# A change to a kernel

A Trainium2 kernel in Tile. Each change is traced through the code before it is run; then its result is given, and at the end why.

## The inputs

From the reference program:

~~~python
kernel_name = 'mk_xattn_ffn_d1_seqx_r4_fa3e8d'
~~~

The reference program's inputs, by name, type and shape:

~~~text
x: float32 [8, 256, 512]
fside_S2_0: float32 [256]
ctx_2048: float32 [8, 256, 512]
L0_xattn_k: float32 [32, 512]
L0_ffn_gate_w: float32 [8, 512]
L0_ffn_shared_wg: float32 [704, 512]
L0_ffn_shared_wu: float32 [704, 512]
L0_ffn_shared_wd: float32 [512, 704]
L0_ffn_exp_wg: float32 [8, 352, 512]
L0_ffn_exp_wu: float32 [8, 352, 512]
L0_ffn_exp_wd: float32 [8, 512, 352]
~~~

## The kernel

This version passes the check below. Parts that the changes do not touch are left out, as marked.

~~~python
from contextlib import ExitStack
import concourse.bass as bass
import concourse.tile as tile
from concourse import mybir
from concourse.masks import make_identity
from concourse._compat import with_exitstack
F32 = mybir.dt.float32
I32 = mybir.dt.int32
AF = mybir.ActivationFunctionType
ALU = mybir.AluOpType
AX = mybir.AxisListType
PE = mybir.EngineType.PE
P = 128
B, D, L = 8, 256, 512
NH = 8
H = D // NH
NT = 16
R = D // NT
NTOK = NT * P
NLB = L // P
NCHUNK = 4
TPC = NT // NCHUNK
TC = TPC * P
NEXP = 8
FF = 352
F_TILES = [(0, 128), (128, 128), (256, 96)]
SFF = 2 * FF
NSF = 6
LAST = SFF % P
HT = TC // 2
NGU = 2 * NLB * FF
NWD = len(F_TILES) * L
Q = 32
NQ = P // Q
HALVES = 2 * NTOK // P
CPE = NTOK // P
SQUARES = (7, 8, 9, 11, 12, 13, 14)
NFIX = 2
NPURE, NPAIR, NFOUR, NCOND = 25, 4, 4, 32
NFIXED = NFIX * NEXP
NDYN = NPURE - NFIXED
FIXED_ENDS = 2 + 2 * NFIX
NMIX = NPAIR + NFOUR
NSURE, NHALF = NPURE + NMIX, NMIX + NCOND
NBLK = NPURE + NHALF
OWN = [e for n in range(2) for e in range(n, NEXP, 2)]
OWN_ROWS = [P - Q if e % 2 else P // 2 for e in range(NEXP)]
SURE_ENDS = 2 * NDYN + NPAIR
FOURS = 1000
HP = P // 2
SIN, SOUT = (0, 0, 1, 1), (0, 1, 1, 0)
BIN, BOUT = (1, 3, 0, 2), (0, 2, 1, 3)
STRAIGHT, TURNED = (6, 7, 4, 5, 3, 2, 5, 4), (2, 3)
TZ = [(d, d - 1) for d in STRAIGHT] + [(d - 1, d) for d in TURNED] + [(1, 0), (0, 1)]
NTZ = len(TZ) * HP
TZ_AT = {(0, 3): 0, (1, 3): 2, (0, 1): 4, (1, 2): 4, (0, 2): 6, (2, 3): 8}
TZ_10, TZ_01 = 10, 11
H9 = 10
EPS = 1e-5
CTXBUFS, TZBUFS = 4, 3
WARM, FILL = 5, 1
LATE = 2
SCALE = 2.5
# ... lines 64 to 78 left out
):
    nc = tc.nc
    V, G, A, T, S = nc.vector, nc.gpsimd, nc.scalar, nc.tensor, nc.sync
    ctx.enter_context(tc.manual_schedule())
    PS = bass.MemoryType.PSUM
    def pool(name, bufs=1, stack=ctx, **kw):
        return stack.enter_context(tc.tile_pool(name=name, bufs=bufs, **kw))
# ... lines 86 to 97 left out
    def load_tile(t):
        if t < NT:
            x1[t] = cvp.tile([P, L], F32, tag="x1", name=f"x1_{t}")
            S.dma_start(out=x1[t], in_=xv[t])
            ctxT[t] = cvp.tile([P, NLB + 2, B, R], F32, tag="ctx", name=f"ctxT_{t}", bufs=CTXBUFS)
            S.dma_start(out=ctxT[t], in_=cT[t])
    def load_residual(t):
        if 0 <= t < NT:
            x2[t] = shp.tile([P, L], F32, tag="x2", name=f"x2_{t}", bufs=9)
            S.dma_start(out=x2[t], in_=x[t])
    def load_toeplitz(h):
        if h < H:
            tzs[h] = cvp.tile([P, NTZ], F32, tag="tz", name=f"tz_{h}", bufs=TZBUFS)
            S.dma_start(out=tzs[h], in_=toep[h])
# ... lines 112 to 115 left out
    ones = const.tile([P, P], F32, name="ones")
    G.memset(ones, 1.0)
    A.activation(const.tile([P, 1], F32, name="table_first"), ones[:, :1], AF.Sqrt)
    filler = rows.tile([P, 2 * P], F32, tag="xg", name="filler")
    G.memset(filler, 0.0)
    ident = kept.tile([P, P], F32, name="ident")
    make_identity(nc, ident)
    skip_sb = const.tile([P, D], F32, name="skip_sb")
    S.dma_start(out=skip_sb, in_=skip.partition_broadcast(P))
    gw_sb = const.tile([P, NLB, 32], F32, name="gw_sb")
    G.memset(gw_sb, 0.0)
    S.dma_start(out=gw_sb[:, :, :NEXP], in_=gwT.rearrange("(k p) e -> p k e", p=P))
    load_tile(2)
    rank = const.tile([P, NEXP], F32, name="rank")
    base = const.tile([P, NEXP], F32, name="base")
# ... lines 131 to 133 left out
    upper = const.tile([P, P], F32, name="upper")
# ... lines 135 to 144 left out
    def iota(name, n, step, mult, base=0, dtype=F32):
        t = const.tile([P, n], dtype, name=name)
        G.iota(
            t,
            pattern=[[step, n]],
            base=base,
            channel_multiplier=mult,
            allow_small_or_imprecise_dtypes=True,
        )
        return t
    tokoff = iota("tokoff", NT, P, 1, base=-NTOK)
    lane = iota("lane", 1, 0, 1)
    place = const.tile([P, NEXP], F32, name="place")
    G.tensor_copy(place, base)
    xn_d = dram.tile([NTOK + 2 * P, L], F32, name="xn_d")
    xv_d = [dram.tile([P, L], F32, name=f"xv_d{t}") for t in range(NT)]
    cv_d = {t: dram.tile([P, L], F32, name=f"cv_d{t}") for t in SQUARES}
    NCOL = NEXP * CPE
    table = dram.tile([P * NCOL, 2], F32, name="table")
    zero = rows.tile([P, L], F32, tag="xg", name="zero")
    G.memset(zero, 0.0)
    S.dma_start(out=table.rearrange("(p c) f -> p (c f)", p=P), in_=zero[:, : 2 * NCOL])
    for at in (slice(NTOK, NTOK + P), slice(NTOK + P, NTOK + 2 * P)):
        S.dma_start(out=xn_d[at, :], in_=zero)
        S.dma_start(out=out[at, :], in_=zero)
    entries = const.tile([P, NCHUNK, TPC, 2, 2], F32, name="entries")
    masks = []
    for n in range(2):
# ... lines 173 to 175 left out
        masks.append(const.tile([P, 2 * TPC + 1, NEXP], F32, name=f"mask{n}"))
        G.memset(masks[n], 0.0)
    wshd = held.tile([P, NSF, L], F32, name="wshd")
    wT = cvp.tile([P, NLB, 2, HT], F32, tag="wT", name="wT", bufs=1)
    wst_d = [dram.tile([P, 14 * P], F32, name=f"wst_d{ft}") for ft in range(NSF - 1)]
    raw, ups = {}, {}
    def raw_load(ft):
        if ft < 2:
            ups[ft] = shp.tile([P, 14, P], F32, tag="wst", name=f"wst_0_{ft}", bufs=2)
            raw[ft] = ups[ft].rearrange("p n m -> p (n m)")
        else:
            own, tag, n = (held, "hT", NSF * TC) if ft % 2 == 0 else (shp, "tb", 4 * TC)
            raw[ft] = own.tile([P, n], F32, tag=tag, name=f"raw_{ft}")[:, : 14 * P]
        S.dma_start(out=raw[ft][:, : 8 * P], in_=sgu[:, ft * 8 * P : (ft + 1) * 8 * P])
    def raw_sums(ft):
        def q(n):
            return raw[ft][:, n * 2 * P : (n + 1) * 2 * P]
        G.tensor_tensor(q(4), q(2), q(3), ALU.add)
        G.tensor_tensor(q(2), q(0), q(2), ALU.subtract)
        G.tensor_tensor(q(5), q(4), q(0), ALU.subtract)
        G.tensor_tensor(q(6), q(1), q(5), ALU.subtract)
    def raw_store(ft):
        S.dma_start(out=wst_d[ft], in_=raw.pop(ft))
    def load_up(n):
        c, ft = divmod(n, NSF)
        last = c == NCHUNK - 1
        if last and ft == 3:
            w = []
            for b0 in range(0, 14, NLB):
                part = rows.tile([P, NLB, P], F32, tag="xg", name=f"wst_{c}_{ft}_{b0}")
# ... lines 206 to 213 left out
        if last and ft == 2:
            flat = shp.tile([P, NLB * TC], F32, tag="xfT", name=f"wst_{c}_{ft}", bufs=2)
            w = flat[:, : 14 * P].rearrange("p (n m) -> p n m", m=P)
        elif last and ft == NSF - 1:
            flat = shp.tile([P, L], F32, tag="x2", name=f"wst_{c}_{ft}", bufs=9)
            w = flat.rearrange("p (n m) -> p n m", m=P)
        else:
            w = shp.tile([P, 14, P], F32, tag="wst", name=f"wst_{c}_{ft}", bufs=2)
# ... lines 222 to 227 left out
    def load_shared():
        S.dma_start(
            out=wshd[:, : NSF - 1], in_=sd[: (NSF - 1) * P].rearrange("(t p) d -> p t d", p=P)
        )
        for half in range(2):
            S.dma_start(
                out=wshd[half * LAST : (half + 1) * LAST, NSF - 1], in_=sd[(NSF - 1) * P :]
            )
    def shared_sums(parts, wT=wT):
        b11, b12 = [wshd[:, 0:2, n : n + HT] for n in (0, HT)]
        b21, b22 = [wshd[:, 2:4, n : n + HT] for n in (0, HT)]
        t1, t2, t3, t4 = [wT[:, n] for n in range(NLB)]
        if 0 in parts:
            G.tensor_tensor(t1, b12, b11, ALU.subtract)
            G.tensor_tensor(t2, b22, t1, ALU.subtract)
        if 1 in parts:
            G.tensor_tensor(t4, b21, t2, ALU.subtract)
            G.tensor_tensor(t3, b22, b12, ALU.subtract)
    def stats(mv, n, src):
        st = small.tile([P, V.BN_STATS_DIM], F32, tag="st", name=f"st{n}")
        V.bn_stats(st, src)
        V.bn_aggr(mv, st)
    eps = const.tile([P, 1], F32, name="eps")
    G.memset(eps, EPS)
    def root(n, var, scale):
        r = small.tile([P, 1], F32, tag="rstd", name=f"rstd{n}", bufs=3)
        A.activation(r, var, AF.Sqrt, scale=scale, bias=eps)
        return r
    def sums_of(src, scratch, n):
        mean = small.tile([P, 1], F32, tag="mean", name=f"mean{n}")
        var = small.tile([P, 1], F32, tag="var", name=f"var{n}")
        A.activation(scratch, src, AF.Identity, accum_out=mean)
        A.mul(mean, mean, -1.0 / L)
        A.activation(scratch, src, AF.Square, bias=mean, accum_out=var)
        return mean, var
    def bias(n, mean, r, sign):
        nb = small.tile([P, 1], F32, tag="nb", name=f"nb{n}", bufs=3)
        V.tensor_scalar(nb, mean, r, sign, ALU.mult, ALU.mult)
        return nb
    def rstd_of(mv, n):
        r = root(n, mv[:, 1:2], 1.0)
        V.reciprocal(r, r)
        nb = small.tile([P, 1], F32, tag="nb", name=f"nb{n}", bufs=3)
        V.scalar_tensor_tensor(nb, mv[:, 0:1], -1.0, r, ALU.mult, ALU.mult)
        return r, nb
    def normed(xn, src, rb):
        A.activation(xn, src, AF.Identity, scale=rb[0], bias=rb[1])
    def transposed(dst, src, n):
        pt = ps_tp.tile([P, NLB, P], F32, tag="tp", name=f"pt{n}")
        for k in range(NLB):
            T.transpose(pt[:, k, :], src[:, k * P : (k + 1) * P], ident)
        A.copy(dst, pt)
    vT, convT, xfT, xn1, xn2 = {}, {}, {}, {}, {}
    def make_first_vT():
        vT[0] = cvp.tile([P, NLB, B, R], F32, tag="vT", name="vT_0", bufs=2)
        xn = xn1.pop(0)
        own = ps_tp.tile([P, NLB, P], F32, tag="tp", name="ptv_own")
        pt = ps_tp.tile([P, NLB, P], F32, tag="tp", name="ptv_0")
# ... lines 286 to 289 left out
        kvs[0] = cvp.tile([P, NLB, B, NH, NH], F32, tag="kv", name="kv_0")
# ... lines 291 to 294 left out
    def make_vT(t):
        vT[t] = cvp.tile([P, NLB, B, R], F32, tag="vT", name=f"vT_{t}", bufs=2)
        transposed(vT[t].rearrange("p k b r -> p k (b r)"), xn1.pop(t), f"v_{t}")
    xq = {}
    def quarters(key, rows_d):
        own, tag = (rows, "xT") if key == ("f", NT - 2) else (cvp, "xq")
        xq[key] = own.tile([P, NQ, P], F32, tag=tag, name=f"xq_{key[0]}{key[1]}", bufs=3)
        for q in range(NQ):
            S.dma_start(
                out=xq[key][q * Q : (q + 1) * Q],
                in_=rows_d[:, q * P : (q + 1) * P].rearrange("(c b) m -> b c m", b=Q),
            )
    def squares_T(dst, key):
        V.transpose(
            dst.rearrange("p k (c b) -> p c k b", b=Q),
            xq.pop(key).rearrange("p c (k a) -> p c k a", a=Q),
        )
    ahead = {}
    def first_sums(t):
        if t >= NT:
            return
        xn1[t] = cvp.tile([P, NQ, NLB, Q], F32, tag="xn1", name=f"xn1_{t}", bufs=2)
        ahead[t] = sums_of(x1[t], xn1[t].rearrange("p s k a -> p (s k a)"), f"1_{t}")
    def first_root(t):
        mean, var = ahead[t]
        ahead[t] = mean, root(f"1_{t}", var, 1.0 / L)
    def first_bias(t):
        mean, r = ahead.pop(t)
        V.reciprocal(r, r)
        rb = r, bias(f"1_{t}", mean, r, 1.0)
        ahead[t] = rb
    def first_norm(t):
        rb = ahead.pop(t)
        xn = xn1.pop(t)
        normed(xn, x1.pop(t).rearrange("p (k s a) -> p s k a", s=NQ, a=Q), rb)
        A.dma_start(out=xv_d[t], in_=xn.rearrange("p s k a -> p (s k a)"))
    def square_vT(t):
        vT[t] = cvp.tile([P, NLB, B, R], F32, tag="vT", name=f"vT_{t}", bufs=2)
        squares_T(vT[t].rearrange("p k b r -> p k (b r)"), ("v", t))
    def second_norm(t, rb):
        own, tag, n = (rows, "xg", 4) if t == NT - 1 else (cvp, "xn2", 2)
        xn = own.tile([P, L], F32, tag=tag, name=f"xn2_{t}", bufs=n)
        normed(xn, x2[t], rb)
        if t < NT - 1:
            A.dma_start(out=xn_d[t * P : (t + 1) * P, :], in_=xn)
            return
        xn2[t] = rows.tile([P, NLB, NQ, Q], F32, tag="xg", name="xn2_kqa")
        A.copy(xn2[t], xn.rearrange("p (q k a) -> p k q a", q=NQ, a=Q))
        S.dma_start(out=xn_d[t * P : (t + 1) * P, :], in_=xn)
    def xfT_of(t):
        c, i = divmod(t, TPC)
        if i == 0:
            xfT[c] = shp.tile([P, NLB, TPC, P], F32, tag="xfT", name=f"xfT_{c}", bufs=2)
        return xfT[c][:, :, i, :]
    def square_xfT(t):
        squares_T(xfT_of(t), ("f", t))
    def make_xfT(t):
        transposed(xfT_of(t), xn2.pop(t).rearrange("p k q a -> p (k q a)"), f"f_{t}")
    kvs, kss, boths = {}, {}, {}
    def head_cols(h):
        t, hh = divmod(h, 2)
        return t, slice(hh * NH, (hh + 1) * NH)
    def multiply(engine, h, at, v):
        t, cols = head_cols(h)
        engine.tensor_tensor(
            kvs[h][:, at],
            v[:, :, cols].unsqueeze(2).to_broadcast([P, B, NH, NH]),
            ctxT[t][:, at, :, cols].unsqueeze(3).to_broadcast([P, B, NH, NH]),
            ALU.mult,
        )
    def make_kv(h):
        if h >= H:
            return
        if h > 0:
            kvs[h] = cvp.tile([P, NLB, B, NH, NH], F32, tag="kv", name=f"kv_{h}")
# ... lines 370 to 372 left out
        if h >= H9:
            ks = rows.tile([P, L], F32, tag="xg", name=f"ks_{h}")
            flat = kv.rearrange("p k b j i -> p k (b j i)")
            G.tensor_tensor(ks, flat[:, BIN.index(0)], flat[:, BIN.index(1)], ALU.add)
            td = cvp.tile([P, 2, P], F32, tag="td", name=f"td_{h}", bufs=2)
# ... lines 378 to 380 left out
    def conv_products(h, between=None):
        kv, tz = kvs.pop(h).rearrange("p k b j i -> p k (b j i)"), tzs.pop(h)
        nine = h >= H9
        if nine:
            ks, td = kss.pop(h)
            same = ps_tp.tile([P, L], F32, tag="tp", name=f"same_{h}")
        pss = {
            n: ps_acc.tile([P, 2, B, NH, NH], F32, tag="acc", name=f"cv_{h}_{n}")
# ... lines 389 to 396 left out
        left = [list(n) for n in total]
        def product(lb, w, x, cols=whole):
            here = [n for n in range(2) if cols.start <= n * HP < cols.stop]
            first = left[lb][here[0]] == total[lb][here[0]]
            for n in here:
                left[lb][n] -= 1
            return T.matmul(
                banks[lb][cols],
                lhsT=w,
                rhs=x,
                start=first,
                stop=all(left[lb][n] == 0 for n in here),
            )
        def of(at, n=2, rows=whole):
            return tz[rows, at * HP : (at + n) * HP]
        def diagonal():
            def corner(lb, same_in, same_out):
                n = SIN[lb] if same_in else 1 - SIN[lb]
                at = TZ_01 if (n == 0) == (same_in == same_out) else TZ_10
                cols = half[SOUT[lb] if same_out else 1 - SOUT[lb]]
                return product(lb, of(at, 1, half[n]), kv[half[n], BIN.index(lb)], cols)
# ... lines 418 to 421 left out
            tc.add_manual_dep(
# ... lines 423 to 433 left out
        else:
            order = [(0, 1), (2, 3)]
            T.matmul(same, lhsT=of(TZ_AT[0, 2]), rhs=ks, start=True, stop=True)
            again, turned = [
                rows.tile([P, L], F32, tag="xg", name=f"{name}_{h}") for name in ("same", "turned")
# ... lines 439 to 456 left out
    def weigh(h, n, ps):
        t, cols = head_cols(h)
        if t not in convT:
            own, tag = (rows, "picked") if t == NT - 1 else (cvp, "conv")
            convT[t] = own.tile([P, NLB, B, R], F32, tag=tag, name=f"convT_{t}", bufs=2)
# ... lines 462 to 465 left out
        prod = cvp.tile([P, 2 * B, NH, NH], F32, tag="prod", name=f"prod_{h}_{n}", bufs=1)
# ... lines 467 to 480 left out
    BY_HEAD = "p k b (h i) -> p (k b h) i"
    def skip_products(h):
# ... lines 483 to 485 left out
        if t not in skips:
            own, tag, n = (rows, "picked", 2) if t == NT - 1 else (cvp, "skip", 2)
            skips[t] = own.tile([P, NLB, B, R], F32, tag=tag, name=f"skip_{t}", bufs=n)
# ... lines 489 to 494 left out
    def skip_sum(t):
        if t >= NT:
            return
        n = 2 * B * 2
        sums[t] = small.tile([P, 3 * n], F32, tag="w", name=f"w_{t}")
        V.tensor_reduce(
            sums[t][:, : 2 * n], skips[t].rearrange(BY_HEAD, i=NH), AX.X, ALU.add
        )
    def skip_turn(t):
        if t >= NT:
            return
        n = 2 * B * 2
        for half in range(2):
            A.copy(
                sums[t][half * HP : (half + 1) * HP, 2 * n :],
                sums[t][(1 - half) * HP : (2 - half) * HP, :n],
            )
    def skip_spread(t):
        if t >= NT:
            return
        G.tensor_tensor(
            skips[t].rearrange(BY_HEAD, i=NH),
            ctxT[t][:, 2:].rearrange(BY_HEAD, i=NH),
            sums.pop(t)[:, 2 * B * 2 :].unsqueeze(2).to_broadcast([P, NLB * B * 2, NH]),
            ALU.mult,
        )
    def add_skip(t):
        V.tensor_tensor(convT[t], convT[t], skips.pop(t), ALU.add)
    res = {}
    def residual_T(t):
        pt = ps_tp.tile([P, NLB, P], F32, tag="tp", name=f"ptr_{t}")
        for k in range(NLB):
            T.transpose(pt[:, k, :], convT[t][:, k].rearrange("p b r -> p (b r)"), ident)
        res[t] = pt
    def residual_squares(t):
        rt = rows.tile([P, NQ, NLB, Q], F32, tag="xT", name=f"rt_{t}", bufs=3)
# ... lines 531 to 534 left out
        S.dma_start(out=cv_d[t], in_=rt.rearrange("p j k a -> p (j k a)"))
        rd = rows.tile([P, NQ, NLB, Q], F32, tag="xT", name=f"rd_{t}", bufs=3)
# ... lines 537 to 542 left out
    def add_residual(t):
        if t not in SQUARES:
            add_residual_T(t)
            return
        V.tensor_tensor(x2[t], x2[t], res.pop(t), ALU.add)
    def add_residual_T(t):
        ps = res.pop(t).rearrange("p k (i a) -> p k i a", a=Q)
        v = x2[t].rearrange("p (i k a) -> p k i a", i=NQ, a=Q)
        V.tensor_tensor(v, v, ps, ALU.add)
    lg, plT, picks = {}, {}, {}
    scatters = []
    def route_logits(c):
        pl = ps_tp.tile([P, TC], F32, tag="tp", name=f"pl_{c}")
        for k in range(NLB):
            T.matmul(
                pl[32 * k : 32 * (k + 1)],
                lhsT=gw_sb[:, k, :],
                rhs=xfT[c][:, k].rearrange("p i t -> p (i t)"),
                start=True,
                stop=True,
            )
        lg[c] = small.tile([P, TC], F32, tag="lg", name=f"lg_{c}")
        A.copy(lg[c], pl)
    def route_T(c):
        plT[c] = ps_tp.tile([P, TPC, P], F32, tag="tp", name=f"plT_{c}")
        for i in range(TPC):
            T.transpose(plT[c][:, i, :], lg[c][:, i * P : (i + 1) * P], ident)
    shape = [P, TPC, NEXP]
    def along(t):
        return t.unsqueeze(2).to_broadcast(shape)
    def route_scores(c, between=None):
        logit = small.tile(shape, F32, tag="logit", name=f"logit_{c}")
        V.tensor_reduce(
            logit,
            plT[c].rearrange("p i (k e) -> p i e k", k=NLB)[:, :, :NEXP, :],
            AX.X,
            ALU.add,
        )
        if between:
            between()
        A.activation(plT[c][:, :, :NEXP], logit, AF.Sigmoid)
    def route_pick(c):
        def rt(name, s=shape, dtype=F32):
            return small.tile(s, dtype, tag=name, name=f"{name}_{c}")
        ps = plT.pop(c)
        def pt(n, m=NEXP):
            return ps[:, :, 32 * n : 32 * n + m]
        score, left, key = pt(0), pt(1), pt(2)
        best = rt("best", [P, TPC])
        top, sel = [], []
        for n in range(2):
            src = left if n else score
            top.append(rt(f"top{n}", [P, TPC]))
            sel.append(rt(f"sel{n}"))
# ... lines 597 to 601 left out
            if n == 0:
                V.scalar_tensor_tensor(left, sel[0], -2.0, score, ALU.mult, ALU.add)
        second, den = pt(3, 1)[:, :, 0], ps[:, :, 3 * 32 + 1]
        V.tensor_reduce(second, left, AX.X, ALU.max)
        V.tensor_tensor(den, top[0], second, ALU.add)
        V.tensor_scalar(den, den, 1e-20, 1.0 / SCALE, ALU.add, ALU.mult)
# ... lines 608 to 616 left out
    def route_ranks(c):
        _, _, mask = picks[c]
        ps = ps_tp.tile([P, TPC + 1, NEXP], F32, tag="tp", name=f"rk_{c}")
        for n in range(TPC + 1):
            T.matmul(
                ps.rearrange("p i e -> p (i e)"),
                lhsT=ones if n else upper,
                rhs=mask[:, TPC - n : 2 * TPC + 1 - n].rearrange("p i e -> p (i e)"),
                start=(n == 0),
                stop=(n == TPC),
            )
        ranks[c] = ps
    def route_places(c):
        def rt(name, s=shape, dtype=F32):
            return small.tile(s, dtype, tag=name, name=f"{name}_{c}")
        sel, entry, _ = picks.pop(c)
        ps = ranks.pop(c)
# ... lines 634 to 640 left out
        for n in range(2):
            at, to = rt("at"), rt(f"to{n}", [P, TPC], I32)
            V.tensor_tensor(at, pos, sel[n], ALU.mult)
            with nc.allow_low_precision(reason="whole numbers below 2**14"):
                V.tensor_reduce(to, at, AX.X, ALU.add)
            for i in range(TPC):
                ins = G.indirect_dma_start(
                    out=table,
                    out_offset=bass.IndirectOffsetOnAxis(ap=to[:, i : i + 1], axis=0),
                    in_=entry[:, i, n, :],
                    in_offset=None,
                    bounds_check=P * NCOL - 1,
                    oob_is_err=True,
                )
                tc.declare_no_dep(ins.ins, group="table", reason="no two rows have one place")
                tc.add_to_no_dep_group("table", ins.ins)
                scatters.append(ins)
    hTs, tbs = {}, {}
    owed = []
    def token_sums(c, engine):
        tb = tbs[c] = shp.tile([P, 4, 2, HT], F32, tag="tb", name=f"tb_{c}")
        b11, b12, b21, b22 = [
            xfT[c][:, k : k + 2].rearrange("p k i t -> p k (i t)")[:, :, n : n + HT]
            for k in (0, 2)
            for n in (0, HT)
        ]
        t1, t2, t3, t4 = [tb[:, n] for n in range(4)]
        engine.tensor_tensor(t1, b12, b11, ALU.subtract)
        engine.tensor_tensor(t2, b22, t1, ALU.subtract)
        engine.tensor_tensor(t4, b21, t2, ALU.subtract)
        engine.tensor_tensor(t3, b22, b12, ALU.subtract)
    def seven(pair, w, moving, g, u):
        b11, b21, b22, t = moving
        first, second = slice(0, HT), slice(HT, TC)
        p11, p12, p21, p22 = [pair[:, n, at] for n in range(2) for at in (first, second)]
        products, copied = {0: [], 1: []}, {0: [], 1: []}
        def free_of(ins, others):
            for other in others:
                tc.declare_no_dep(ins.ins, other.ins, reason="it is of the other bank")
        def product(bank, ps, a, x, start=False):
            for k in range(2):
                ins = T.matmul(
                    ps,
                    lhsT=w[2 * a + k],
                    rhs=x[:, k],
                    start=start and k == 0,
                    stop=k == 1,
                    skip_group_check=True,
                )
                free_of(ins, copied[1 - bank])
                products[bank].append(ins)
        def copy(bank, to, ps):
            ins = A.copy(to, ps)
            free_of(ins, products[1 - bank])
            copied[bank].append(ins)
        def front():
            product(1, p22, 0, b11, True)
            yield
            product(0, p12, 4, t[:, 0], True)
            yield
        def front_copies():
            copy(1, g[:, first], p22)
            copy(0, u[:, second], p12)
        def back():
# ... lines 705 to 714 left out
            yield
            copy(1, u[:, first], p22)
        return front, front_copies, back, free_of, products, copied
    begun = {}
    def begin_seven(c, ft):
# ... lines 720 to 723 left out
        if ft == 0:
            hTs[c] = held.tile([P, NSF, TC], F32, tag="hT", name=f"hT_{c}")
        pair = ps_acc.tile([P, 2, TC], F32, tag="acc", name=f"gu_{c}_{ft}")
        g = shp.tile([P, TC], F32, tag="g", name=f"g_{c}_{ft}", bufs=2)
        u = hTs[c][:, ft, :]
        def rhs(k, at):
            return xfT[c][:, k : k + 2].rearrange("p k i t -> p k (i t)")[:, :, at]
        first, second = slice(0, HT), slice(HT, TC)
        moving = rhs(0, first), rhs(2, first), rhs(2, second), tbs[c]
        front, front_copies, back, free_of, products, copied = seven(pair, w, moving, g, u)
        def gate():
            ask(n)
            ins = V.tensor_tensor(pair[:, 0], pair[:, 0], g, ALU.add)
            free_of(ins, products[1] + copied[1][-1:])
            silu = A.activation(g, pair[:, 0], AF.Silu)
            count_on()
            def up(parts=(0, 1)):
                if 0 in parts:
                    ins = V.tensor_tensor(pair[:, 1], pair[:, 1], u, ALU.add)
                    free_of(ins, [silu])
                    count_on()
                if 1 in parts:
                    V.tensor_tensor(u, pair[:, 1], g, ALU.mult)
                    count_on()
            return up
        return front, front_copies, back, gate
    def is_seven(c, ft):
        return ft < NSF - 1
    def seven_step(c, ft):
        at = up_step, c, ft
        if at not in begun:
            begun[at] = begin_seven(c, ft)
            yield from begun[at][0]()
            begun[at][1]()
        _, _, back, gate = begun.pop(at)
        yield from back()
        owed.append(gate)
    counts_left = []
    def count_on():
        for rest in counts_left:
            next(rest, None)
    asks, held_back = [], [False]
    def ask(n):
        if held_back[0]:
            asks.append(n)
        else:
            load_next(n)
    def ask_held():
        held_back[0] = False
        while asks:
            load_next(asks.pop(0))
    def load_next(n):
        most = (NCHUNK - 1) * NSF - 1
        ahead = {most: (n + 2, n + 3, n + 6, n + 4), most + 1: (n + 4,)}
        for m in ahead.get(n, (n + 2,) if n < most else ()):
            load_up(m)
    def up_step(c, ft):
# ... lines 781 to 786 left out
        g = ps_acc.tile([P, 2, TC], F32, tag="acc", name=f"gu_{c}_{ft}")[:, 0]
# ... lines 788 to 792 left out
        sg = shp.tile([P, TC], F32, tag="g", name=f"sg_{c}_{ft}", bufs=2)
        alone = c == NCHUNK - 2
        A.activation(sg[:w], g[:w], AF.Sigmoid if alone else AF.Silu)
        def rest():
            load_next(n)
            if alone:
                V.tensor_tensor(sg[:w], sg[:w], g[:w], ALU.mult)
            for half in range(2):
                V.tensor_tensor(
                    by_half(hTs[c][half * w : (half + 1) * w, ft], half),
                    by_half(sg[:w], half),
                    by_half(u, half),
                    ALU.mult,
                )
        owed.append(rest)
    def by_half(a, half):
        return a.rearrange("p (i h t) -> p i h t", h=2, t=P)[:, :, half]
    pair, both = [], []
    def down_step(c, i):
        settle()
        t = c * TPC + i
        if i % 2 == 0:
            both.append(ps_acc.tile([P, 2, L], F32, tag="acc", name=f"dn_{t}"))
        ps = both[-1][:, i % 2]
        for ft in range(NSF - 1):
# ... lines 818 to 826 left out
        if i % 2 == 0:
            return
        for half, (tt, pp) in enumerate(pair):
            at = slice(half * LAST, (half + 1) * LAST)
            j = tt - c * TPC
# ... lines 832 to 841 left out
        def rest():
            for tt, pp in ready:
                V.tensor_tensor(x2[tt], pp, x2[tt], ALU.add)
                (A if tt >= NT - TPC else S).dma_start(
                    out=out[tt * P : (tt + 1) * P, :], in_=x2[tt]
                )
        owed.append(rest)
    down_sums, late_wT = {}, []
    def make_down_sums(c, i, engine=G, to=None):
        h = hTs[c]
        a, b = [slice((i + n) * P, (i + n + 1) * P) for n in range(2)]
        if to is None:
            s = xfT[c].rearrange("p k i t -> p (k i t)")[:, i * 3 * P :]
            to = [s[:, n * 2 * P : (n + 1) * 2 * P] for n in range(3)]
# ... lines 856 to 863 left out
    def begin_down(c, i):
        h, tt = hTs[c], c * TPC + i
        acc = ps_acc.tile([P, 2, L], F32, tag="acc", name=f"dn_{tt}")
        own, tag = (rows, "picked") if c == NCHUNK - 2 else (shp, "g")
        g, u = [own.tile([P, L], F32, tag=tag, name=f"dg_{tt}_{n}", bufs=2) for n in range(2)]
        first, second = slice(0, HT), slice(HT, L)
        sums = wT if c < NCHUNK - 2 else late_wT[0]
        moving = wshd[:, 0:2, first], wshd[:, 2:4, first], wshd[:, 2:4, second], sums
        front, front_copies, back, free_of, products, copied = seven(
            acc, down_sums.pop((c, i)), moving, g, u
        )
        return front, front_copies, back, (acc, g, u, free_of, copied)
    def down_seven(c, i):
        settle()
        at = down_seven, c, i
        if at not in begun:
# ... lines 880 to 882 left out
        _, _, back, (acc, g, u, free_of, copied) = begun.pop(at)
# ... lines 884 to 908 left out
        def rest():
            for n, part in enumerate((g, u)):
                t = tt + n
                V.tensor_tensor(acc[:, n], acc[:, n], part, ALU.add)
                V.tensor_tensor(x2[t], acc[:, n], x2[t], ALU.add)
                (A if t >= NT - TPC else S).dma_start(
                    out=out[t * P : (t + 1) * P, :], in_=x2[t]
                )
        owed.append(rest)
    def is_begun(f, *a):
        return f is down_seven or f is up_step and is_seven(*a)
# ... lines 920 to 931 left out
    def settle_first():
        later = [f() for f in owed]
        owed.clear()
        return [f for f in later if f]
    def settle():
        for f in settle_first():
            f()
    def g(name, s, dtype=F32):
        return const.tile(s, dtype, name=name)
    def block_experts():
        V.tensor_tensor(place, place, beyond, ALU.subtract)
        counts = small.tile([P, TC], F32, tag="lg", name="counts")
# ... lines 944 to 952 left out
        V.tensor_reduce(nblk, full, AX.X, ALU.add)
        left = g("left", [P, NEXP])
        V.scalar_tensor_tensor(left, nblk, -float(P), place, ALU.mult, ALU.add)
        V.tensor_scalar(halves, left, float(Q), None, ALU.is_gt)
        both_kinds = g("both_kinds", [P, NEXP])
        V.tensor_scalar(both_kinds, left, float(HP), None, ALU.is_gt)
        V.scalar_tensor_tensor(fours, left, 0.0, both_kinds, ALU.is_gt, ALU.add)
        V.tensor_tensor(fours, fours, halves, ALU.subtract)
        three = [P, 3, NEXP, NEXP]
# ... lines 962 to 981 left out
        ek = kept.tile([P, NDYN], I32, name="ek")
        with nc.allow_low_precision(reason="whole numbers below 8"):
            V.tensor_reduce(ek, past[:, :, : NEXP - 1], AX.X, ALU.add)
        V.tensor_tensor(past, past, gap.unsqueeze(1).to_broadcast(full_k), ALU.mult)
# ... lines 986 to 991 left out
        )
        V.tensor_scalar(pick[:, :NFIXED], fixed, lane, None, ALU.is_equal)
        return ek, pick, kinds, both_kinds, ends
    def half_experts(kinds, both_kinds, ends):
        nblk, halves, fours = [kinds[:, n] for n in range(3)]
        most = NEXP - 1
        V.tensor_scalar(nblk, nblk, 2.0, None, ALU.mult)
        first = g("first", [P, NEXP])
        V.tensor_tensor(first, nblk, first_of, ALU.add)
        bounds = g("bounds", [P, 2 * NEXP])
        V.tensor_scalar(bounds[:, :NEXP], ends[:, 0], 2.0, None, ALU.mult)
        begin = g("begin", [P, 1])
        V.tensor_scalar_max(begin, bounds[:, most:NEXP], 2.0 * NDYN)
        V.tensor_scalar(bounds[:, NEXP:], ends[:, 1], begin, None, ALU.add)
        skip_by = g("skip_by", [P, 2 * NEXP])
        V.tensor_scalar(skip_by[:, :NEXP], nblk, -1.0, float(HALVES), ALU.mult, ALU.add)
# ... lines 1008 to 1016 left out
        scratch = small.tile([P, TC], F32, tag="lg", name="past_half")
        past = scratch[:, : n * 2 * NEXP].rearrange("p (i e) -> p i e", e=2 * NEXP)
        half = g("half", [P, NHALF])
        for at in (slice(0, n), slice(n, NHALF)):
# ... lines 1021 to 1030 left out
        V.scalar_tensor_tensor(which, fours, float(FOURS), ends[:, 2], ALU.mult, ALU.add)
        V.tensor_tensor(first, first, both_kinds, ALU.add)
        V.scalar_tensor_tensor(first, first, float(FOURS), fours, ALU.add, ALU.mult)
        behind = g("behind", [P, 1])
        V.tensor_scalar_max(behind, bounds[:, 2 * NEXP - 1 :], float(SURE_ENDS))
        more_fours = fourno[:, NFOUR:]
        V.tensor_scalar(more_fours, more_fours, behind, None, ALU.subtract)
        V.scalar_tensor_tensor(
            more_fours, more_fours, float(FOURS + 1 + NFOUR), more_fours, ALU.is_ge, ALU.mult
        )
        eh = kept.tile([P, NHALF], I32, name="eh")
        any_half = g("any_half", [P, 2, NHALF])
        used = kept.tile([P, 1], I32, name="used")
# ... lines 1044 to 1051 left out
        )
        V.tensor_tensor(found, found, first.unsqueeze(1).to_broadcast(any_four), ALU.mult)
        yield
        four = g("four", [P, NFOUR + NCOND])
# ... lines 1056 to 1076 left out
        yield
        V.tensor_scalar(own_block, own_block, lane, None, ALU.is_equal)
        for n in range(2):
            V.tensor_scalar(any_half[:, n], half, float(-n), lane2, ALU.add, ALU.is_equal)
# ... lines 1081 to 1086 left out
    def load_table():
        tab = rows.tile([P, P, 2], F32, tag="picked", name="tab", bufs=2)
        ins = S.dma_start(out=tab, in_=table.rearrange("(k b) f -> k b f", b=P))
        for s in scatters:
            tc.add_manual_dep(
                ins.ins,
                s.ins.name,
                mybir.DependencyInfo(mybir.DependencyClass.Sync, mybir.DependencyReason.DATA),
                reason="the table's rows come from all of them",
            )
        return tab
    row = kept.tile([P, NBLK], I32, name="row")
    second_row = kept.tile([P - Q, NMIX], I32, name="second_row")
    gate = kept.tile([P, NBLK], F32, name="gate")
    def lay_rows(to, ps, name, at=slice(0, P)):
        spare = g(name, [P, to.shape[1]])
        V.scalar_tensor_tensor(
            spare[at], ps, 0.0, spare_rows[at, : to.shape[1]], ALU.is_equal, ALU.mult
        )
        V.scalar_tensor_tensor(to, ps, float(NTOK), spare[at], ALU.add, ALU.add)
    def slots(tab, pick):
        ps = ps_tp.tile([P, 2, NPURE], F32, tag="tp", name="slots_ps")
        for f in range(2):
            T.matmul(ps[:, f, :], lhsT=tab[:, :, f], rhs=pick, start=True, stop=True)
        lay_rows(row[:, :NPURE], ps[:, 0, :], "spare")
        V.tensor_copy(gate[:, :NPURE], ps[:, 1, :])
    def half_slots(any_half, own_block):
        ps = ps_tp.tile([P, 2, NHALF + NMIX], F32, tag="tp", name="halves_ps")
        second = ps_tp.tile([P, NMIX], F32, tag="tp", name="second_ps")
# ... lines 1116 to 1129 left out
        for cols, n in kinds_of:
# ... lines 1131 to 1136 left out
            )
        fours = slice(NPURE + NPAIR, NSURE)
        for n, (at, cols, src) in enumerate((
            (front, slice(NPURE, NBLK), slice(0, NHALF)),
            (slice(HP, P), slice(NPURE, NSURE), slice(NHALF, NHALF + NMIX)),
            (slice(Q, HP), fours, slice(NHALF + NPAIR, NHALF + NMIX)),
        )):
            lay_rows(row[at, cols], ps[at, 0, src], f"spare_{n}", at)
            V.tensor_copy(gate[at, cols], ps[at, 1, src])
        for cols, n in kinds_of:
            at = slice(0, n)
            lay_rows(second_row[at, cols], second[at, cols], f"spare_second_{n}", at)
    def first_of_all(t):
        mv = small.tile([P, V.BN_AGGR_DIM], F32, tag="mv", name=f"mvp_{t}")
        stats(mv, f"p_{t}", x1[t])
        xn1[t] = cvp.tile([P, L], F32, tag="xn1", name=f"xn1_{t}", bufs=2)
        r = root(f"p_{t}", mv[:, 1:2], 1.0)
        V.reciprocal(r, r)
        src, k = x1.pop(t), BIN.index(0)
        own = slice(k * P, (k + 1) * P)
        for at in (own, slice(0, k * P), slice((k + 1) * P, L)) if t == 0 else (slice(0, L),):
            V.tensor_scalar(xn1[t][:, at], src[:, at], mv[:, 0:1], r, ALU.subtract, ALU.mult)
    first_of_all(0)
    warm = ps_acc.tile([P, 2, L], F32, tag="acc", name="warm")[:, 0, : 2 * P]
    def fill(n):
        for _ in range(n):
            T.matmul(warm, lhsT=ones, rhs=filler, start=True, stop=True)
# ... lines 1164 to 1174 left out
    def iota_in(t, n, step, base):
        G.iota(
            t,
            pattern=[[step, n]],
            base=base,
            channel_multiplier=0,
            allow_small_or_imprecise_dtypes=True,
        )
# ... lines 1183 to 1186 left out
    not_after = const.tile([P, NEXP, NEXP], F32, name="not_after")
# ... lines 1188 to 1202 left out
    fixed = const.tile([P, NFIXED], F32, name="fixed")
# ... lines 1204 to 1210 left out
    spare_rows = const.tile([P, NHALF], F32, name="spare_rows")
# ... lines 1212 to 1240 left out
    def step():
        nonlocal done
        _, f, *a = next(todo)
        for _ in f(*a):
            pass
        done += 1
    for h in range(H):
# ... lines 1248 to 1256 left out
        for f, ft in raw_plan.get(h, ()):
# ... lines 1258 to 1261 left out
        ready = done < h - 10 and steps[done][0] <= h
        between = copies = None
        if c >= 0 and r == 7:
            make_down_sums(c, 0)
        if ready and is_begun(*steps[done][1:]):
            def between(at=steps[done][1:]):
                begun[at] = (begin_seven if at[0] is up_step else begin_down)(*at[1:])
                for _ in begun[at][0]():
                    pass
            def copies(at=steps[done][1:]):
                begun[at][1]()
# ... lines 1273 to 1276 left out
        def second_stats():
            add_residual(t - 1)
            mv = small.tile([P, V.BN_AGGR_DIM], F32, tag="mv", name=f"mv_{h}")
            stats(mv, f"2_{t}", x2[t - 1])
            return mv
        def second_bias(mv, r):
            V.reciprocal(r, r)
            return r, bias(f"2_{t}", mv[:, 0:1], r, -1.0)
        def put_second(rb):
            second_norm(t - 1, rb)
            quarters(("f", t - 1), xn_d[(t - 1) * P : t * P, :])
        def put_first():
            first_norm(t + 2)
            quarters(("v", t + 2), xv_d[t + 2])
# ... lines 1291 to 1367 left out
        for f, ft in raw_plan.get(h, ()):
# ... lines 1369 to 1404 left out
    def advance(n):
        for _ in range(n):
            next(products)
    conv_scope.close()
    wgu_pool = pool("wgu", side="right", reuse_waits="tile")
    wgu_sb = wgu_pool.tile([P, NEXP, NGU], F32, name="wgu_sb")
    def load_wgu(e, n=2):
        m = 2 * NLB
        A.dma_start(
            out=wgu_sb[:, e : e + n].rearrange("p e (c f) -> p (e c) f", f=FF),
            in_=egu[e * m : (e + n) * m].rearrange("c p f -> p c f"),
        )
# ... lines 1417 to 1427 left out
    mv = small.tile([P, V.BN_AGGR_DIM], F32, tag="mv", name="mv_last")
# ... lines 1429 to 1437 left out
        S.dma_start(out=out[t * P : (t + 1) * P, :], in_=x2[t])
# ... lines 1439 to 1444 left out
    s = [rows.tile([P, 4 * P], F32, tag="xT", name=f"down_sums_{n}", bufs=3) for n in range(2)]
# ... lines 1446 to 1464 left out
    for _ in counts_left.pop():
# ... lines 1466 to 1470 left out
    xn_q = xn_d.rearrange("t (q l) -> (t q) l", q=NQ)
    xgs, xTs, eks = {}, {}, {}
    late = []
    def send_late():
        while late:
            send, *half = late.pop()
            send(*half)
    picked_ds = {}
    def rows_in(b):
        return P if b < NSURE else HP
    def gather(b):
        n = rows_in(b)
        own = rows if b < NSURE else spare
        picked = own.tile([P, L], F32, tag="picked", name=f"picked_{b}", bufs=2 if b < NSURE else 1)
        G.indirect_dma_start(
            out=picked[:n],
            out_offset=None,
            in_=xn_d,
            in_offset=bass.IndirectOffsetOnAxis(ap=row[:n, b : b + 1], axis=0),
# ... lines 1490 to 1492 left out
        picked_d = dram.tile([n, L], F32, name=f"picked_d_{b}")
        S.dma_start(out=picked_d, in_=picked[:n])
        picked_ds[b] = picked_d
    def bring(b):
        n, picked_d = rows_in(b), picked_ds.pop(b)
        xgs[b] = (rows if b < NSURE else spare).tile([P, NQ, P], F32, tag="xg", name=f"xg_{b}")
        for q in range(NQ):
            S.dma_start(
                out=xgs[b][q * Q : (q + 1) * Q, : n // Q],
                in_=picked_d[:, q * P : (q + 1) * P].rearrange("(c b) m -> b c m", b=Q),
            )
    def load_ek(b):
        i = b - NPURE
        if b < NFIXED:
            eks[b] = [(slice(0, P), b // NFIX)]
            return
        e = nc.values_load(
# ... lines 1510 to 1515 left out
        n = (P if i < 0 else Q if NPAIR <= i < NMIX else HP)
        eks[b] = [(slice(0, n), e)]
        if 0 <= i < NMIX:
            eks[b] += [(slice(at, at + n), OWN[i]) for at in range(n, P, n)]
    def weights(sb, b, e, at, n):
        most = NEXP if b >= NFIXED else e + 1
        w = sb[:, :most].rearrange("p e f -> p (e f)")
        at = e * sb.shape[2] + at
        return w[:, at : at + n] if isinstance(e, int) else w[:, bass.ds(at, n)]
    def block_T(b):
        own = (rows, 3) if b < NSURE else (spare, 1)
        nq = rows_in(b) // Q
        xTs[b] = own[0].tile([P, NLB, NQ, Q], F32, tag="xT", name=f"xT_{b}", bufs=own[1])
        V.transpose(
            xTs[b][:, :, :nq].rearrange("p k c b -> p c k b"),
            xgs.pop(b)[:, :nq].rearrange("p c (k a) -> p c k a", a=Q),
        )
    AHEAD = 2
    REST_AT = 14
    seq = list(range(NPURE))
    for i in range(NMIX):
        seq.insert(8 + i + i // 4 * 6, NPURE + i)
    for k in range(AHEAD + 3):
        gather(seq[k])
        if k:
            bring(seq[k - 1])
    for k in range(AHEAD):
        load_ek(seq[k])
    advance(4 + 7 + NLB)
    block_T(seq[0])
    advance(5)
    block_T(seq[1])
    for _ in products:
        pass
    settle()
    block_T(seq[AHEAD])
    ps_scope.close()
    shared_scope.close()
    wd_pool = pool("wd", reuse_waits="tile")
    wd_sb = wd_pool.tile([P, NEXP, NWD], F32, name="wd_sb")
    def load_wd(e):
        if e >= NEXP:
            return
        wde = wd_sb[:, e].rearrange("p (t d) -> p t d", d=L)
        S.dma_start(
            out=wde[:, 0:2, :], in_=ed[e, 0 : 2 * P].rearrange("(t p) d -> p t d", p=P)
        )
        S.dma_start(out=wde[: FF - 2 * P, 2, :], in_=ed[e, 2 * P : FF])
    for e in range(AHEAD):
        load_wd(e)
    blk = pool("blk", 3, reuse_waits="tile")
    ps_y = pool("ps_y", 2, space=PS, reuse_waits="tile")
    ps_b = pool("ps_b", 2, space=PS, reuse_waits="tile")
    spare = pool("spare", reuse_waits="tile")
    ps_spare = pool("ps_spare", space=PS, reuse_waits="tile")
    NF = len(F_TILES)
    hs, hTb, sent = {}, {}, {}
    def up_products(k, ps, m, js, free_of=()):
        for j in js:
            for at, e in eks[k]:
                ins = T.matmul(
                    ps[at, m, :FF],
                    lhsT=xTs[k][:, j].rearrange("p c b -> p (c b)")[:, at],
                    rhs=weights(wgu_sb, k, e, (m * NLB + j) * FF, FF),
                    start=(j == 0),
                    stop=(j == NLB - 1),
                )
                for other in free_of:
                    tc.declare_no_dep(ins.ins, other.ins, reason="it is of the other bank")
    def block_up(k, last, between=None):
        n = rows_in(k)
        ps = (ps_b if k < NSURE else ps_spare).tile([P, 2, L], F32, tag="up", name=f"up_{k}")
        up_products(k, ps, 0, range(NLB))
        hk = (blk if k < NSURE else spare).tile([P, FF], F32, tag="h", name=f"h_{k}")
# ... lines 1590 to 1599 left out
        hp = blk.tile([P, NF, NQ, Q], F32, tag="h", name=f"hp_{k}")
        for q0, q1, n in ((0, NQ - 1, NF), (NQ - 1, NQ, NF - 1)):
            squares = slice(q0 * NF * Q, (q0 * NF + (q1 - q0) * n) * Q)
            V.tensor_tensor(
                hp[:, :n, q0:q1].rearrange("p t q a -> p q t a"),
# ... lines 1605 to 1609 left out
    def last_hT(k):
        hp = hs.pop(k).rearrange("p t q a -> p (t q a)")
        pt = ps_y.tile([P, NF, P], F32, tag="dn", name=f"hT_ps_{k}")
        hT = blk.tile([P, NF, NQ, Q], F32, tag="hT", name=f"hTb_{k}")
        for ft, (f0, fw) in enumerate(F_TILES):
            T.transpose(pt[:fw, ft], hp[:, f0 : f0 + fw], ident)
        A.copy(hT[:, : NF - 1].rearrange("p t c b -> p t (c b)"), pt[:, : NF - 1])
        V.tensor_copy(hT[:fw, NF - 1].rearrange("p c b -> p (c b)"), pt[:fw, NF - 1])
        hTb[k] = hT
    def block_hT(k):
        hk = hs.pop(k)
        hT = (blk if k < NSURE else spare).tile([P, NF, NQ, Q], F32, tag="hT", name=f"hTb_{k}")
        for c in range(rows_in(k) // Q):
            for q in range(NQ):
                n = min(NF, FF // Q - q * NF)
                V.transpose(
                    hT[q * Q : (q + 1) * Q, :n, c],
                    hk[c * Q : (c + 1) * Q, q * NF * Q : (q * NF + n) * Q].rearrange(
                        "p (t a) -> p t a", a=Q
                    ),
                )
        hTb[k] = hT
    def block_down(k):
        if k < NSURE:
            ps = ps_y.tile([P, L], F32, tag="dn", name=f"y_{k}")
        else:
            ps = ps_spare.tile([P, 2, L], F32, tag="up", name=f"y_{k}")[:, 0]
        hT = hTb.pop(k)
        for ft, (_, fw) in enumerate(F_TILES):
            for at, e in eks[k]:
                T.matmul(
                    ps[at],
                    lhsT=hT[:fw, ft].rearrange("p c b -> p (c b)")[:, at],
                    rhs=weights(wd_sb, k, e, ft * L, L)[:fw],
                    start=(ft == 0),
                    stop=(ft == NF - 1),
                )
        y = (blk if k < NSURE else spare).tile([P, L], F32, tag="y", name=f"ys_{k}", bufs=4 if k < NSURE else 1)
        n = rows_in(k)
        by = gate[:n, k : k + 1]
        of_A = L // 2 if k == seq[NSURE - 1] else L
        A.activation(y[:n, :of_A], ps[:n, :of_A], AF.Copy, scale=by)
        if of_A < L:
            V.tensor_scalar(y[:n, of_A:], ps[:n, of_A:], by, None, ALU.mult)
        def send(at, index, col):
            ins = G.indirect_dma_start(
                out=out,
                out_offset=bass.IndirectOffsetOnAxis(
                    ap=index[: at.stop - at.start, col : col + 1], axis=0
                ),
                in_=y[at],
                in_offset=None,
                bounds_check=NTOK + 2 * P - 1,
                oob_is_err=True,
                compute_op=ALU.add,
            )
            if index is row and col < NFIXED:
                sent[col] = ins
                if col % NFIX:
                    tc.declare_no_dep(
                        ins.ins, sent[col - 1].ins, reason="one expert has a token once"
                    )
        send(eks[k][0][0], row, k)
        if len(eks[k]) > 1:
            late.append((send, slice(eks[k][0][0].stop, P), second_row, k - NPURE))
    more = nc.values_load(
        used[0:1, 0:1], min_val=SURE_ENDS, max_val=SURE_ENDS + NCOND,
        skip_runtime_bounds_check_because="the rows fill at most so many halves",
    )
    def rest_of_blocks():
        with tc.If(more > SURE_ENDS):
            for b in range(NSURE, NBLK):
                gather(b)
                bring(b)
                load_ek(b)
                block_T(b)
                block_up(b, False)
                block_hT(b)
                block_down(b)
    last = NSURE - 1
    CLOSER = 4
    for k in range(NSURE):
        if k + AHEAD < NSURE:
            load_ek(seq[k + AHEAD])
        if k > 0:
            load_wd(k + 1)
        if k in (2, 4):
            load_wgu(NEXP - 3 + k // 2, 1)
        if k + AHEAD + 3 < NSURE:
            gather(seq[k + AHEAD + 3])
        if k + AHEAD + 2 < NSURE:
            bring(seq[k + AHEAD + 2])
        send_late()
        if k == REST_AT:
            rest_of_blocks()
        block_up(seq[k], k == last, (lambda: block_down(seq[last - 1])) if k == last else None)
        if k < last:
            block_hT(seq[k])
        if 0 < k < NSURE - AHEAD:
            block_T(seq[k + AHEAD])
        if 2 <= k <= CLOSER:
            block_down(seq[k - 2])
        if CLOSER <= k < last:
            block_down(seq[k - 1])
    ps = ps_b.tile([P, LATE, L], F32, tag="up", name="dn_late")
    cols = [slice((TPC - LATE + i) * P, (TPC - LATE + i + 1) * P) for i in range(LATE)]
    def late_products(i, fts):
        for ft in fts:
            T.matmul(
                ps[:, i],
                lhsT=hTs[last_c][:, ft, cols[i]],
                rhs=wshd[:, ft, :],
                start=(ft == 0),
                stop=False,
            )
    late_products(0, range(1))
    last_hT(seq[last])
    late_products(0, range(1, 2))
    block_down(seq[last])
    late_products(0, range(2, NSF - 1))
    late_rows = []
    for i in range(LATE):
        t = NT - LATE + i
        late_rows.append(blk.tile([P, L], F32, tag="y", name=f"late_{t}", bufs=4))
        S.dma_start(out=late_rows[i], in_=out[t * P : (t + 1) * P, :])
    late_products(1, range(NSF - 1))
    for i in range(LATE):
        at = slice(i * LAST, (i + 1) * LAST)
# ... lines 1738 to 1752 left out
def _orders():
    import numpy as np
    l = np.arange(L).reshape(NLB, 2, HP)
    ins = [l[mb, ::-1] if SIN[mb] else l[mb] for mb in BIN]
    outs = [l[lb, ::-1] if SOUT[lb] else l[lb] for lb in BOUT]
    ins, outs = [np.concatenate(o).reshape(L) for o in (ins, outs)]
    return ins, outs, outs.reshape(NLB, NQ, Q).transpose(1, 0, 2).reshape(L)
def _laid_out(a):
    import numpy as np
    def by_quarter(w):
        return w.reshape(NQ, NLB, Q, -1).transpose(1, 0, 2, 3).reshape(L, -1)
    ins, outs, rows = _orders()
# ... lines 1765 to 1769 left out
    ins, outs = np.argsort(rows)[ins], np.argsort(rows)[outs]
    lag = np.arange(HP)[None, :] - np.arange(HP)[:, None]
    padded = np.concatenate([np.zeros((H, P), np.float32), a["L0_xattn_k"]], axis=1)
    toep = np.concatenate(
# ... lines 1774 to 1790 left out
    gu = gu.reshape(NEXP, 2, FF, NQ, NLB, Q).transpose(0, 1, 4, 3, 5, 2)
    nf = len(F_TILES)
    squares = [q * nf + t for t in range(nf) for q in range(NQ) if q * nf + t < FF // Q]
    order = [s * Q + a for s in squares for a in range(Q)]
# ... lines 1795 to 1806 left out
def kernel(**inputs):
# ... lines 1808 to 1813 left out
    for name, a in given.items():
        a = _np.ascontiguousarray(a)
        arrays[f"in_{name}_dram"] = a
        args.append(
            nc.dram_tensor(
# ... lines 1819 to 1821 left out
    args.append(nc.dram_tensor("out_0_dram", (NTOK + 2 * P, L), F32, kind="ExternalOutput").ap())
# ... lines 1823 to 1828 left out
~~~

## The check

Each version is built for the chip and then run in the instruction-level simulator with its race detector on. The run must end, and the outputs must be finite and agree with the reference within bounds. A version can fail by a data race, a semaphore race, a deadlock, NaN or inf, wrong values, a read of memory that it has not written, or a refusal by the build. The simulator fills memory that was never written with NaN and refuses most reads of bytes that still belong to an earlier tile. Tile gives a tile its slot at its first write; tiles of one tag take their slots in the order in which the code first writes them, while other ready work may be reordered; a deadlock over slots is found when the kernel is built.

## Change 1, to the kernel above

~~~diff
--- before.py
+++ after.py
@@ -1648,9 +1648,10 @@
         n = rows_in(k)
         by = gate[:n, k : k + 1]
         of_A = L // 2 if k == seq[NSURE - 1] else L
-        A.activation(y[:n, :of_A], ps[:n, :of_A], AF.Copy, scale=by)
+        left = A.activation(y[:n, :of_A], ps[:n, :of_A], AF.Copy, scale=by)
         if of_A < L:
-            V.tensor_scalar(y[:n, of_A:], ps[:n, of_A:], by, None, ALU.mult)
+            right = V.tensor_scalar(y[:n, of_A:], ps[:n, of_A:], by, None, ALU.mult)
+            tc.declare_no_dep(right.ins, left.ins, reason="other columns")
         def send(at, index, col):
             ins = G.indirect_dma_start(
                 out=out,
~~~

### Trace

1. The diff has one hunk, in `block_down`.
- The ScalarE evacuation `A.activation(y[:n, :of_A], ps[:n, :of_A], AF.Copy, scale=by)` is given the name `left`; its operands are unchanged.
- The VectorE evacuation `V.tensor_scalar(y[:n, of_A:], ps[:n, of_A:], by, None, ALU.mult)` is given the name `right`; its operands are unchanged.
- `tc.declare_no_dep(right.ins, left.ins, reason="other columns")` is added. It touches the PSUM tile `ps` (pool `ps_y`, tag `dn`), the SBUF tile `y` (pool `blk`, tag `y`) and the read of `gate`.

2. On which trips does the new line run? `NSURE = NPURE + NMIX` = 25 + 8 = 33. `of_A = L // 2 if k == seq[NSURE - 1] else L`. `seq` starts as 0..24, and `seq.insert(8 + i + i // 4 * 6, NPURE + i)` inserts 25..28 at positions 8..11 and 29..32 at positions 18..21. All insertions lie before the tail, so `seq[32]` = 24.
- First call, `block_down(seq[0])`, k = 0: `of_A` = 512, the `if of_A < L` is false, there is no `right` and no declaration.
- Middle call, for example k = 29, and the conditional blocks b = 33..64: `of_A` = 512, the same.
- Last call, `block_down(seq[last])`, k = 24: `of_A` = 256, and the declaration is made once.

3. Shapes for k = 24. `rows_in(24)` = 128, since 24 < 33. `ps = ps_y.tile([P, L], F32, tag="dn", name=f"y_{k}")` is 512 fp32 = 2048 bytes per partition, exactly one PSUM bank. `left` reads partitions 0..127, columns 0..255, bytes 0..1023. `right` reads partitions 0..127, columns 256..511, bytes 1024..2047. Both lie in the same bank and cover all four quadrants.

4. Are the SBUF writes in conflict? `left` writes `y[:128, :256]`, `right` writes `y[:128, 256:]`. The bytes are disjoint. `by = gate[:128, 24:25]` is only read by both; its writer is `V.tensor_copy(gate[:, :NPURE], ps[:, 1, :])` in `slots`, and those edges are not named by the declaration. On SBUF the reason "other columns" is true.

5. Do both reads still follow the matmuls? The three `T.matmul(ps[at], ...)` for ft = 0, 1, 2 write `ps`, the last with `stop=True`. The declaration names only the pair (`right`, `left`), so each keeps its own edge from the matmuls. The `send` DMA reads `y[at]`, all 512 columns, and keeps its edges from both writers. The data path to `out` is intact.

6. Was the removed edge only about columns? Before the change, two engines touching one bank of one tile were serialized by Tile, so `right` waited for `left`. The Trainium skill, "PSUM — Partial Sum Buffer", states that any two of TensorE, ScalarE and VectorE on one bank × quadrant at once collide, ScalarE read against VectorE read included, and whether they touch the same bytes or disjoint columns; the guard has to be by bank × quadrant, not by address. By step 3 the pair is exactly that case: one bank, the same quadrants, two engines. The other declarations in the kernel, such as `reason="it is of the other bank"` in `seven` and `up_products`, apply to `[P, 2, L]` tiles whose two halves are separate banks; here the tile has one bank and the split falls inside it.

7. Does another chain still order `right` after `left`? Neighbours on ScalarE: before `left` comes `A.copy(hT[:, : NF - 1]..., pt[:, : NF - 1])` in `last_hT`. Neighbours on VectorE: before `right` comes `V.tensor_copy(hT[:fw, NF - 1]..., pt[:fw, NF - 1])`. Both feed the matmuls of `block_down(24)`, so they precede both evacuations and order neither against the other. What `right` waits for is the matmuls into `ps`, the slot of `y` and `gate`; none of these depends on `left`. In the other direction, `left` waits for the same three things and none depends on `right`. No printed instruction stands between the two lines. Both become ready on the completion of the same last matmul, with no semaphore between them.

8. Remaining places. No tile, tag or `bufs` changes, so space and slot order stay as they were, and dropping an edge adds no cycle. Using `.ins` of an engine result has the form of `free_of(ins, ...)` on results of `A.copy` and `V.tensor_tensor`, and no operand changes engine or memory. The lines after the last `for i in range(LATE)` are left out; they come after `right` in the code.

9. Weighing. The only fault found is the unordered pair of steps 6 and 7: a ScalarE read and a VectorE read of the one bank of `y_24`, over the same quadrants. The lack of ordering holds on every schedule, and k = 24 always runs. Values in the simulator would be right, as both accesses are reads; the doubt is whether the build objects first. The forecast is a PSUM bank conflict reported by the race detector in the last `block_down`.

Verdict before the run: it fails with a data race (chance of passing: 10 in 100).

### Result

The version failed with a data race.

~~~text
PsumBankConflict: PSUM bank conflict (core 0): Activation READ(y_24_7288) and the earlier DVE READ(y_24_7288) both use PSUM bank 1, partitions 0-31, and nothing orders them: the earlier instruction is DVE instruction #1219 and engine Activation is only synchronized with DVE instructions through #1218.
Prior Instruction I-7294 : DVE TensorScalarPtr wait:S[PE_49]>=1982 out=[dt.float32@ys_24_7292_set+256:[[512, 128], [1, 256]]] in=[dt.float32@y_24_7288_set+256:[[512, 128], [1, 256]], dt.float32@gate_195_set+24:[[65, 128], [1, 1]]] op0=AluOpType.mult reverse0=False op1=AluOpType.bypass reverse1=False apply_transpose=False is_tensor_scalar_addr=False is_scalar_tensor_tensor=False is_tensor_tensor_scan=False negate_second_output=False  update:S[DVE_49]++1
Current Instruction I-7293 : ACT Activation wait:S[PE_49]>=1982 out=[dt.float32@ys_24_7292_set:[[512, 128], [1, 256]]] in=[dt.float32@y_24_7288_set:[[512, 128], [1, 256]], 0, dt.float32@gate_195_set+24:[[65, 128], [1, 1]], 0] func=ActivationFunctionType.Copy  update:S[Activation_49]++1
~~~

## Trying a fix

Steps 6 and 7 found this fault: DVE I-7294 (`right`) and Activation I-7293 (`left`) both read `y_24_7288` in bank 1 after `PE_49` reaches 1982, unordered. A repair keeping the declaration needs one bank per half; a `ps_b` tile supplies two.

~~~diff
--- before.py
+++ after.py
@@ -1631,26 +1631,30 @@
         hTb[k] = hT
     def block_down(k):
-        if k < NSURE:
-            ps = ps_y.tile([P, L], F32, tag="dn", name=f"y_{k}")
+        if k == seq[NSURE - 1]:
+            two = ps_b.tile([P, 2, L], F32, tag="up", name=f"y_{k}")
+            parts = [two[:, m, : L // 2] for m in range(2)]
+        elif k < NSURE:
+            parts = [ps_y.tile([P, L], F32, tag="dn", name=f"y_{k}")]
         else:
-            ps = ps_spare.tile([P, 2, L], F32, tag="up", name=f"y_{k}")[:, 0]
+            parts = [ps_spare.tile([P, 2, L], F32, tag="up", name=f"y_{k}")[:, 0]]
+        width = L // len(parts)
         hT = hTb.pop(k)
         for ft, (_, fw) in enumerate(F_TILES):
             for at, e in eks[k]:
-                T.matmul(
-                    ps[at],
-                    lhsT=hT[:fw, ft].rearrange("p c b -> p (c b)")[:, at],
-                    rhs=weights(wd_sb, k, e, ft * L, L)[:fw],
-                    start=(ft == 0),
-                    stop=(ft == NF - 1),
-                )
+                for m, ps in enumerate(parts):
+                    T.matmul(
+                        ps[at],
+                        lhsT=hT[:fw, ft].rearrange("p c b -> p (c b)")[:, at],
+                        rhs=weights(wd_sb, k, e, ft * L + m * width, width)[:fw],
+                        start=(ft == 0),
+                        stop=(ft == NF - 1),
+                    )
         y = (blk if k < NSURE else spare).tile([P, L], F32, tag="y", name=f"ys_{k}", bufs=4 if k < NSURE else 1)
         n = rows_in(k)
         by = gate[:n, k : k + 1]
-        of_A = L // 2 if k == seq[NSURE - 1] else L
-        left = A.activation(y[:n, :of_A], ps[:n, :of_A], AF.Copy, scale=by)
-        if of_A < L:
-            right = V.tensor_scalar(y[:n, of_A:], ps[:n, of_A:], by, None, ALU.mult)
-            tc.declare_no_dep(right.ins, left.ins, reason="other columns")
+        left = A.activation(y[:n, :width], parts[0][:n], AF.Copy, scale=by)
+        if width < L:
+            right = V.tensor_scalar(y[:n, width:], parts[1][:n], by, None, ALU.mult)
+            tc.declare_no_dep(right.ins, left.ins, reason="it is of the other bank")
         def send(at, index, col):
             ins = G.indirect_dma_start(
~~~

The last block's 256-column halves now lie in separate banks, each with its own start and stop, so the declared pair shares no PSUM bank. No pool grows. The new risk is a third `up` tile after `up_24` and `dn_late`: it takes the slot of `up_24`, whose readers precede `last_hT` and hence these matmuls, so no deadlock is expected. Left-out tail lines and the finer weight offsets leave a small doubt. Chance of passing: 87 in 100.

The patched version passed the check.

The run confirms that separate banks for the two reads cure the fault; the patched version was not run on a chip. Both engines, the column split and the declaration remain; the last block issues six matmuls for three. The cause's "needs one bank per half" is too strong: halves in different quadrants of one bank do not collide either. That the readers of `up_24` precede `last_hT` rests partly on left-out lines.

## Why change 1 failed

The rule comes from the Trainium skill, "PSUM — Partial Sum Buffer": two engines on one bank × quadrant at once collide, read against read and disjoint columns included. Before the change, Tile's edge between two engines on one bank protected the two reads. By the same page a chip raises `PSUM_COLLISION` and colliding readers mostly get wrong data, so there the failing version is at risk whenever the reads overlap in time.

The trace in hindsight. The forecast was right. Step 6 decided it, by bank and quadrants instead of columns, and step 7 showed that no other chain orders the pair; both findings hold. One side remark of step 6 is false as written: not all the other declarations in the kernel apply to `[P, 2, L]` tiles, since those with `reason="no two rows have one place"` and `reason="one expert has a token once"` free indirect DMAs into `table` and `out`. Its remark on the declarations in `seven` rests partly on left-out lines and did not bear on the finding. The result settles the doubt of step 9: the build did not object before the race detector did. The patched version passed with the declaration kept, so the fault was the shared bank left unordered and not the declaration as such.

To carry over. When a `declare_no_dep` frees PSUM accesses of two different engines among TensorE, ScalarE and VectorE, and nothing else orders them, compute the bank and quadrants of each operand: disjoint columns inside one 2 KiB bank can still collide where a quadrant is shared, reads included.
